# A change to a kernel

A Trainium2 kernel in Tile. Each change is traced through the code before it is run; then its result is given, and at the end why.

## The inputs

From the reference program:

~~~python
kernel_name = 'mk_adaln_attn_ffn_d1_seqx_r4_553b1d'
~~~

The reference program's inputs, by name, type and shape:

~~~text
x: float32 [8, 512, 256]
cond_1024: float32 [8, 256]
L0_cond_Wx: float32 [256, 256]
L0_cond_Wh: float32 [256, 256]
L0_cond_b: float32 [256]
L0_attn_A_log: float32 [64]
L0_attn_D: float32 [256]
L0_attn_C_re: float32 [256, 64]
L0_attn_C_im: float32 [256, 64]
L0_attn_log_dt: float32 [256]
L0_cond2_W_f: float32 [256, 256]
L0_cond2_b_f: float32 [256]
L0_cond2_W_i: float32 [256, 256]
L0_cond2_b_i: float32 [256]
L0_cond2_W_h: float32 [256, 256]
L0_cond2_b_h: float32 [256]
L0_ffn_router_w: float32 [256, 16]
L0_ffn_router_b: float32 [16]
L0_ffn_w_gate: float32 [16, 256, 352]
L0_ffn_w_up: float32 [16, 256, 352]
L0_ffn_w_down: float32 [16, 352, 256]
L0_ffn_sw_gate: float32 [256, 352]
L0_ffn_sw_up: float32 [256, 352]
L0_ffn_sw_down: float32 [352, 256]
~~~

## The kernel

This version passes the check below. Parts that the changes do not touch are left out, as marked.

~~~python
import numpy as np
from contextlib import ExitStack
import concourse.bass as bass
import concourse.tile as tile
from concourse import mybir
from concourse.masks import make_identity
F32 = mybir.dt.float32
F32R = mybir.dt.float32r
F16 = mybir.dt.float16
I32 = mybir.dt.int32
U32 = mybir.dt.uint32
AF = mybir.ActivationFunctionType
ALU = mybir.AluOpType
AX = mybir.AxisListType
PSUM = bass.MemoryType.PSUM
DRAM = bass.MemoryType.DRAM
B, T, D = 8, 512, 256
C, L, W, NCHEAP = 16, 32, 40, 20
NS = 64
CL = 64
GP = 16
NG = 128 // GP
E, F, CAP = 16, 352, 640
CARRY_TOL = 2e-6
WARM = 16
def body(tc, A, out, dbg=None):
    nc = tc.nc
    dbg = dbg or {}
    with ExitStack() as es:
        const = es.enter_context(tc.tile_pool(name="const", bufs=1))
        dram = es.enter_context(tc.tile_pool(name="dram", bufs=1, space=DRAM))
        ident = const.tile([128, 128], F32, name="ident")
        make_identity(nc, ident)
        idh = const.tile([128, 128], F16, name="idh")
        nc.vector.tensor_copy(idh, ident)
        h0T = const.tile([128, 2, B], F32, name="h0T")
        slab = es.enter_context(tc.tile_pool(name="slab", bufs=1))
# ... lines 38 to 41 left out
        if "x1" in dbg:
            nc.sync.dma_start(dbg["x1"].rearrange("(k p) b t -> p k b t", p=128), x1)
            return
        stage_ffn(tc, A, es, ident, h0T, x1, slab, dram, out, dbg)
def carry_differs(nc, pool, pt, ident, s0, end):
    df = pool.tile([128, 2, 120], F32, tag="df", name="df", bufs=1)
    nc.vector.tensor_tensor(df, s0[:, :, 8:128], end[:, :, 0:120], ALU.subtract)
    mx = pool.tile([128, 1], F32, tag="mx", name="mx", bufs=1)
    nc.vector.tensor_reduce(mx, df.rearrange("p k n -> p (k n)"), AX.X, ALU.max, apply_absolute_value=True)
    p = pt.tile([128, 512], F32, tag="pt", name="p")
    nc.tensor.transpose(p[0:1, 0:128], mx, ident)
    m1 = pool.tile([1, 1], F32, tag="m1", name="m1", bufs=1)
    nc.vector.tensor_reduce(m1, p[0:1, 0:128], AX.X, ALU.max)
    flag = pool.tile([1, 1], I32, tag="flag", name="flag", bufs=1)
    nc.vector.tensor_scalar(flag, m1, CARRY_TOL, None, ALU.is_gt)
    return flag
def stage_rnn_conv(tc, A, es, ident, idh, h0T, slab, dram, dbg):
    nc = tc.nc
    xp = es.enter_context(tc.tile_pool(name="xp", bufs=1))
    x32 = xp.tile([128, 2, L, 128], F32, name="x32")
    tabs = es.enter_context(tc.tile_pool(name="tabs", bufs=1))
    tw = es.enter_context(tc.tile_pool(name="tw", bufs=1))
    cst = es.enter_context(tc.tile_pool(name="cst", bufs=1))
    pt = es.enter_context(tc.tile_pool(name="pt", bufs=1, space=PSUM))
    NB = 3
    tab = [tabs.tile([128, 6, 2, GP * NS], F16, name=f"tab{i}") for i in range(NB)]
    xw = slab.tile([128, L, 2, 2, 128], F16, tag="A", name="xw")
    H = slab.tile([128, 2, T, 2, B], F16, tag="B", name="H")
    NA = W - L
    order = list(range(L - NA, L)) + list(range(0, L - NA))
    S = 256.0
    with ExitStack() as r:
        wk = r.enter_context(tc.tile_pool(name="wk", bufs=2))
        wp = r.enter_context(tc.tile_pool(name="wp", bufs=1))
        pr = r.enter_context(tc.tile_pool(name="pr", bufs=2, space=PSUM))
        pw = r.enter_context(tc.tile_pool(name="pw", bufs=3, space=PSUM))
# ... lines 78 to 82 left out
        wz = tw.tile([128, 256], F16, tag="t2", name="wz")
        nc.vector.memset(wz, 0.0)
        pz = pt.tile([128, 512], F32, tag="pt", name="pz")
        for _ in range(WARM):
            nc.tensor.matmul(pz[:, 0:256], wz[:, 0:128], wz, start=True, stop=True)
        def weight(nm, q, tag):
            w = tw.tile([128, 2, 256], F32, tag=tag, name="w")
            q.dma_start(w, A[nm].rearrange("(k p) n -> p k n", p=128))
            hi = wp.tile([128, 2, 256], F16, name="hi" + nm)
            lo = wp.tile([128, 2, 256], F16, name="lo" + nm)
            nc.vector.tensor_scalar(hi, w, S, None, ALU.mult)
            nc.vector.scalar_tensor_tensor(lo, w, S, hi, ALU.mult, ALU.subtract)
            return hi, lo
        wxh, wxl = weight("L0_cond_Wx", nc.scalar, "t1")
        bias = wp.tile([128, 2], F32, name="bias")
# ... lines 98 to 100 left out
        s0 = wp.tile([128, 2, 128], F32, name="s0")
        end = wp.tile([128, 2, 128], F32, name="end")
        def xprep():
            for g in range(L // 4):
                t0 = order[g * 4]
                xh = wk.tile([128, 2, 512], F16, tag="xh", name="xh")
                xl = wk.tile([128, 2, 512], F16, tag="xl", name="xl")
                for k in range(2):
                    xf = x32[:, k, t0:t0 + 4, :].rearrange("p t n -> p (t n)")
                    nc.vector.tensor_copy(xh[:, k, :], xf)
                    nc.vector.tensor_tensor(xl[:, k, :], xf, xh[:, k, :], ALU.subtract)
                yield
                for m in range(2):
                    p = pw.tile([128, 512], F32, tag="pw", name="pw")
                    seq = [(w, x, k) for (w, x) in ((wxh, xh), (wxl, xh), (wxh, xl)) for k in range(2)]
                    for n, (w, x, k) in enumerate(seq):
                        nc.tensor.matmul(p, w[:, k, m * 128:(m + 1) * 128], x[:, k, :], start=(n == 0), stop=(n == 5))
                    pv = p.rearrange("p (t n) -> p t n", t=4)
                    hi, lo = xw[:, t0:t0 + 4, 0, m, :], xw[:, t0:t0 + 4, 1, m, :]
                    nc.scalar.activation(hi, pv, AF.Identity, bias=bias[:, m:m + 1])
                    nc.vector.scalar_tensor_tensor(lo, pv, bias[:, m:m + 1], hi, ALU.add, ALU.subtract)
                    yield
        def state(full):
            st = []
            for z in range(2):
                hs = wk.tile([128, 2, 2, 64], F16, tag=f"hs{z}", name="hs")
                st.append((hs[:, 0], hs[:, 1], wk.tile([128, 2, 64], F32, tag=f"hf{z}", name="hf", bufs=1) if full else None))
            return st
        def state_H(t):
            st = []
            for z in range(2):
                hl = []
                for q in range(2):
                    o = H[:, q, L - 1 - t, :, :]
                    hl.append(bass.AP(tensor=o.tensor, offset=o.offset + (C - 1 - z * 8) * L * 16,
                                      ap=[list(o.ap[0]), [8, 2], [-16 * L, 8], [1, 8]]))
                st.append((hl[0], hl[1], wk.tile([128, 2, 64], F32, tag=f"hf{z}", name="hf", bufs=1)))
            return st
        pmm = InOrder(tc, nc.tensor.matmul)
        def lanes(v, lo):
            return v[:, :, lo:64] if len(v.shape) == 3 else v
        def step(tau, coff, hin, cheap, dst, keep=None):
            for z in range(2):
                lo, n = max(coff - z * 64, 0), 64 - max(coff - z * 64, 0)
                x0 = z * 64 + lo - coff
                ps = pr.tile([128, 2, 64], F32, tag=f"pr{z}", name="ps")
                seq = [(m, idh, xw[:, tau, q, m, x0:x0 + n]) for q in range(1 if cheap else 2) for m in range(2)]
                if hin is not None:
                    for w, q in [(whh, 0)] if cheap else [(whh, 0), (whl, 0), (whh, 1)]:
                        seq += [(m, w[:, k, m * 128:(m + 1) * 128], lanes(hin[z][q], lo)[:, k]) for k in range(2) for m in range(2)]
                for c, (m, w, v) in enumerate(seq):
                    pmm(ps[:, m, lo:64], w, v, start=(c == 0), stop=(c >= len(seq) - 2), skip_group_check=True)
                hi, low, hf = dst[z]
                like = lambda v: v.rearrange("p k (c b) -> p k c b", b=B) if len(hi.shape) == 4 else v
                nc.scalar.activation(lanes(hi, lo), like(ps[:, :, lo:64]), AF.Tanh, scale=1 / S)
                if hf is not None:
                    hv = keep[:, :, z * 64 + lo:z * 64 + 64] if keep is not None else hf[:, :, lo:64]
                    nc.scalar.activation(hv, ps[:, :, lo:64], AF.Tanh, scale=1 / S)
                    nc.vector.tensor_tensor(lanes(low, lo), like(hv), lanes(hi, lo), ALU.subtract)
        def main_phase(side=None):
            st = state(False)
            for z in range(2):
                src = s0[:, :, z * 64:(z + 1) * 64]
                nc.vector.tensor_copy(st[z][0], src)
                nc.vector.tensor_tensor(st[z][1], src, st[z][0], ALU.subtract)
            for t in range(L):
                nx = state_H(t)
                step(t, 0, st, False, nx, end if t == L - 1 else None)
                st = nx
                if side is not None:
                    side(t)
        prep = xprep()
        for _ in range(3):
            next(prep)
        tables = None
        steps = [(L - NA + w, 16) for w in range(NA)] + [(w, 8) for w in range(L)]
        st = None
        for n, (tau, coff) in enumerate(steps):
            next(prep, None)
            if n == 0:
                whh, whl = weight("L0_cond_Wh", nc.scalar, "t2")
            if n == 4:
                tables = s4d_tables(tc, A, cst, pt, ident, tab, dram)
                table_values, place = tables[0:2]
            if n > 4 and n % 10 == 5 and n // 10 < NB:
                hl = table_values(n // 10, tw, True)
                if n > 10:
                    nc.gpsimd.memset(tab[n // 10].rearrange("p a h n -> p (a h n)").bitcast(F32), 0.0)
                place(n // 10, hl, tab[n // 10])
            nx = state(n + 1 >= NCHEAP)
            if n == NA - 1:
                nc.vector.tensor_copy(nx[0][0][:, :, 8:16], h0T)
            step(tau, coff, st, n < NCHEAP, nx, s0 if n == len(steps) - 1 else None)
            st = nx
        nc.vector.tensor_copy(s0[:, :, 0:8], h0T)
        table_values, place, dec, mask = tables
        hl3 = []
        main_phase(lambda t: hl3.append(table_values(3, tw, True)) if t == 2 else None)
        flag = carry_differs(nc, wk, pt, ident, s0, end)
        fv = nc.values_load(flag[0:1, 0:1], min_val=0, max_val=1)
        with tc.If(fv > 0):
# ... lines 202 to 204 left out
    if "u" in dbg:
        uo = dbg["u"]
        for hl in range(2):
            for k in range(2):
                nc.sync.dma_start(uo[hl, k * 128:(k + 1) * 128], H[:, hl, :, k])
        return None
    U = slab.tile([128, 128, 2, 64], F16, tag="A", name="U")
    with ExitStack() as r:
        pu = r.enter_context(tc.tile_pool(name="pu", bufs=4, space=PSUM))
        n = 0
        for b in range(B):
            for hl in range(2):
                pp = pu.tile([128, 8, 128], F16, tag="pu", name="pp")
# ... lines 218 to 221 left out
                if n % 2 == 0:
                    nc.scalar.copy(U[:, :, hl, b * 8:(b + 1) * 8], src)
                else:
                    nc.vector.tensor_copy(U[:, :, hl, b * 8:(b + 1) * 8], src)
                n += 1
    Y = U.rearrange("p q l n -> p q (l n)").bitcast(F32)
    with ExitStack() as r:
        pg = r.enter_context(tc.tile_pool(name="pg", bufs=2, space=PSUM))
        py = r.enter_context(tc.tile_pool(name="py", bufs=2, space=PSUM))
        cw = r.enter_context(tc.tile_pool(name="cw", bufs=2))
        tw2 = r.enter_context(tc.tile_pool(name="tw2", bufs=1))
        t3 = slab.tile([128, 6, 2, GP * NS], F16, tag="B", name="t3")
        tab = tab + [t3]
        NB += 1
        fl = lambda t: t.rearrange("p q b c -> p (q b c)")
        nc.vector.memset(t3[:, 0:3], 0.0)
        nc.gpsimd.memset(t3[:, 3:6], 0.0)
        place(3, hl3[0], t3)
        vals = {4: table_values(4, tw2, False), 5: table_values(5, tw, False)}
        for g in range(NG * 2):
# ... lines 242 to 245 left out
            G = pg.tile([128, 8, 64], F32, tag="pg", name="G")
            Yp = py.tile([128, 8, 8, 8], F32, tag="py", name="Yp")
# ... lines 248 to 250 left out
            dm = cw.tile([128, 8, 8, 8], F32, tag="dm", name="dm")
            nc.gpsimd.tensor_tensor(dm, dec[:, g * 8:g * 8 + 8].unsqueeze(2).unsqueeze(3).broadcast_to([128, 8, 8, 8]),
                                    mask.unsqueeze(1).unsqueeze(1).broadcast_to([128, 8, 8, 8]), ALU.mult)
            S_ = cw.tile([128, 8, 8, 8], F32, tag="S", name="S")
            nc.vector.tensor_tensor_scan(fl(S_), fl(dm), G.rearrange("p q n -> p (q n)"), 0.0, ALU.mult, ALU.add)
            R = cw.tile([128, 2, 8, 8, 7], F16, tag="R", name="R")
            Sv = S_.rearrange("p q b c -> p (q b) c")[:, :, 0:7]
            Rv = R.rearrange("p l q b c -> p l (q b) c")
            nc.scalar.copy(Rv[:, 0], Sv)
            nc.vector.tensor_tensor(Rv[:, 1], Sv, Rv[:, 0], ALU.subtract)
            for q in range(8):
                yv = Yp[:, q].rearrange("p b c -> p (b c)")
                for n, (a, l) in enumerate(((0, 0), (1, 0), (0, 1))):
                    nc.tensor.matmul(yv, tv[:, a, q], U[:, g * 8 + q, l, :], start=(q == 0 and n == 0), stop=False, skip_group_check=True)
            for q in range(8):
                for n, (a, l) in enumerate(((0, 0), (1, 0), (0, 1))):
                    nc.tensor.matmul(Yp[:, q, :, 1:8], qv[:, a, q], R[:, l, q], start=False, stop=(n == 2), skip_group_check=True)
            nc.scalar.copy(Y[:, g * 8:(g + 1) * 8, :], Yp.rearrange("p q b c -> p q (b c)"))
            if z == 1 and gg + NB < NG:
                place(gg + NB, vals.pop(gg + NB), tb)
                if gg + NB + 2 < NG:
                    vals[gg + NB + 2] = table_values(gg + NB + 2, tw if gg % 2 else tw2, False)
        x1 = slab.tile([128, 2, B, T], F32, tag="B", name="x1")
        px = r.enter_context(tc.tile_pool(name="px", bufs=3, space=PSUM))
        xv = x32.rearrange("p k t (c r b) -> p k b c r t", r=2, b=B)
        for b in range(B):
            for c4 in range(2):
                p = px.tile([128, 4, 2, 64], F32, tag="px", name="p")
                for j in range(4):
                    nc.tensor.transpose(p[:, j].rearrange("p h t -> p (h t)"), Y[:, :, b * 8 + c4 * 4 + j], ident)
                for k in range(2):
                    nc.vector.tensor_tensor(
                        x1[:, k, b, c4 * 256:(c4 + 1) * 256].rearrange("p (c r t) -> p c r t", c=4, r=2),
                        p[:, :, k, :].rearrange("p c (r t) -> p c r t", r=2),
                        xv[:, k, b, c4 * 4:c4 * 4 + 4], ALU.add)
    return x1
def s4d_tables(tc, A, cst, pt, ident, tab, dram):
    nc = tc.nc
    dtp = cst.tile([128, 128], F32, name="dtp")
    dtrow = cst.tile([128, 128], F32, name="dtrow")
    arow = cst.tile([128, NS], F32, name="arow")
    acol = cst.tile([128, 1], F32, name="acol")
    ct = cst.tile([128, 128], F32, name="ct")
    dcol = cst.tile([128, 2], F32, name="dcol")
# ... lines 295 to 306 left out
    dec = cst.tile([128, 128], F32, name="dec")
    nc.scalar.activation(dec, dta, AF.Exp, scale=-float(CL))
    tcol = cst.tile([128, NS], F32, name="tcol")
    nc.gpsimd.iota(tcol, [[1, NS]], base=1, channel_multiplier=0, allow_small_or_imprecise_dtypes=True)
    ri = cst.tile([128, 1], I32, name="ri")
    nc.gpsimd.iota(ri, [[0, 1]], base=0, channel_multiplier=1)
    nc.vector.tensor_scalar(ri, ri, 1, None, ALU.arith_shift_right)
    scol = cst.tile([128, 1], F32, name="scol")
    nc.vector.tensor_copy(scol, ri)
    nc.vector.tensor_scalar(scol, scol, -1.0, None, ALU.mult)
    ones2 = cst.tile([128, 2], F16, name="ones2")
# ... lines 318 to 320 left out
    mask = cst.tile([128, 8], F32, name="mask")
    nc.vector.memset(mask, 1.0)
    nc.vector.memset(mask[:, 0:1], 0.0)
    clear = lambda t: t.rearrange("p a h n -> p (a h n)").bitcast(F32)
    nc.gpsimd.memset(clear(tab[0]), 0.0)
    k0 = cst.tile([128, 2], F32, name="k0")
    one2 = cst.tile([128, 2], F32, name="one2")
    nc.vector.tensor_copy(one2, ones2)
    p = pt.tile([128, 512], F32, tag="pt", name="p")
    nc.tensor.matmul(p[:, 0:2], ct, one2, start=True, stop=True)
    nc.vector.tensor_tensor(k0, p[:, 0:2], dcol, ALU.add)
    k0hl = cst.tile([128, 2, 2], F16, name="k0hl")
    nc.vector.tensor_copy(k0hl[:, 0, :], k0)
    nc.vector.tensor_tensor(k0hl[:, 1, :], k0, k0hl[:, 0, :], ALU.subtract)
    KR = 2 * CL + 1
    kd = dram.tile([NG, 2, 2, KR, GP], F16, name="kd")
# ... lines 337 to 340 left out
    def table_values(g, tw, early):
        f2 = lambda v: v.rearrange("p a b -> p (a b)")
        sub = nc.gpsimd.tensor_tensor if early else nc.vector.tensor_tensor
        cp = nc.vector.tensor_copy if early else nc.scalar.copy
        hl = tw.tile([128, 4, GP * NS], F16, tag="hl", name="hl")
        h4 = hl.rearrange("p a (n q) -> p a n q", q=GP)
        for z in range(2):
            ps = slice(g * GP + z * 8, g * GP + z * 8 + 8)
            bp = lambda v: v[:, ps].unsqueeze(1).broadcast_to([128, NS, 8])
            bn = lambda v: v.unsqueeze(2).broadcast_to([128, NS, 8])
            ph, pl, qh, ql = (h4[:, a, :, z * 8:z * 8 + 8] for a in range(4))
            t2 = tw.tile([128, NS, 8], F32, tag="t2", name="t2")
# ... lines 353 to 355 left out
            cp(qh, t2)
            sub(ql, t2, qh, ALU.subtract)
        pk = pt.tile([128, GP, 2], F32, tag="pt", name="pk")
        qv = hl.rearrange("p a (t q) -> p a q t", q=GP)
# ... lines 360 to 362 left out
        kh = tw.tile([CL, 2, 2, GP], F16, tag="kh", name="kh")
        pkv = pk[0:CL].rearrange("p q h -> p h q")
        nc.vector.tensor_copy(kh[:, :, 0, :], pkv)
        nc.vector.tensor_tensor(kh[:, :, 1, :], pkv, kh[:, :, 0, :], ALU.subtract)
        nc.sync.dma_start(kd[g, :, :, CL + 1:KR, :].rearrange("h l t q -> t (h l) q"), kh.rearrange("p h l q -> p (h l) q"))
        for z in range(2):
            ps = slice(g * GP + z * 8, g * GP + z * 8 + 8)
            ph, pl = (h4[:, a, :, z * 8:z * 8 + 8] for a in range(2))
            t1 = tw.tile([128, NS, 8], F32, tag="t1", name="t1")
# ... lines 372 to 374 left out
            cp(ph, t1)
            sub(pl, t1, ph, ALU.subtract)
        return hl
    def place(g, hl, dst):
        for h in range(2):
            nc.sync.dma_start(dst[h::2, 0:2, h, :], hl[h::2, 0:2])
            nc.sync.dma_start(dst[h * 64:(h + 1) * 64, 2:4, h, :], hl[h * 64:(h + 1) * 64, 2:4])
            sl = kd[g, h, 0].rearrange("t q -> (t q)")[0:CL * GP]
            ap = bass.AP(tensor=sl.tensor, offset=sl.offset + GP, ap=[[GP, 64], [KR * GP, 2], [1, CL * GP]])
            nc.sync.dma_start(dst[h::2, 4:6, h, :], ap)
    return table_values, place, dec, mask
class InOrder:
    def __init__(self, tc, fn, last=None):
        self.tc, self.fn, self.last = tc, fn, last if last is not None else []
    @classmethod
    def joined(cls, other, fn):
        return cls(other.tc, fn, other.last)
    def __call__(self, *args, **kw):
        ins = self.fn(*args, **kw)
        if self.last:
            self.tc.add_manual_dep(ins.ins, self.last.pop().ins.name, mybir.DependencyInfo(mybir.DependencyClass.NoSync, mybir.DependencyReason.DATA),
                                   reason="table sets of ScalarE in turn")
        self.last.append(ins)
        return ins
def split_r(copy, tt, hi, lo, src):
    copy(hi, src)
    tt(lo, src, hi.bitcast(F32), ALU.subtract)
def stage_mlp(nc, fg, wg, wu, wd):
    r = [fg.tile([128, 2, F], F32, tag=tag, name="r") for tag in "fg"] + [fg.tile([128, 3, 256], F32, tag="f", name="r")]
    for t, w in zip(r, (wg, wu)):
        nc.sync.dma_start(t, w.rearrange("(k p) f -> p k f", p=128))
    nc.sync.dma_start(r[2][:, 0:2, :], wd[0:256, :].rearrange("(k p) d -> p k d", p=128))
    nc.sync.dma_start(r[2][0:96, 2, :], wd[256:352, :])
    return r
def weight_tiles(wsp):
    return ([wsp.tile([128, 2, 2, F], F32R, tag=t, name=t) for t in ("gh", "gl")]
            + [wsp.tile([128, 3, 256], F32R, tag=t, name=t) for t in ("dh", "dl")])
def split_mlp(r, W, copy, tt):
    gh, gl, dh, dl = W
    for gu in range(2):
        for k in range(2):
            split_r(copy, tt, gh[:, k, gu], gl[:, k, gu], r[gu][:, k])
            yield
    for n, k in ((128, slice(0, 2)), (96, slice(2, 3))):
        split_r(copy, tt, dh[:n, k], dl[:n, k], r[2][:n, k])
        yield
def prep_mlp(nc, fg, wsp, wg, wu, wd):
    W = weight_tiles(wsp)
    for _ in split_mlp(stage_mlp(nc, fg, wg, wu, wd), W, nc.scalar.copy, nc.vector.tensor_tensor):
        pass
    return W
FCH = ((0, 128), (128, 128), (256, 96))
def gate_up(nc, pgu, wk, W, xh, xl, n, acth, actl, o0, q, tags, side=None):
    gh, gl = W[0], W[1]
    for j, (f0, fw) in enumerate(FCH):
        pq = []
        for gu in range(2):
            p = pgu.tile([128, 512], F32, tag=tags[gu], name="p")
            c = 0
            for k in range(2):
                for (w, x) in ((gh, xh), (gl, xh), (gh, xl)):
                    q.mm(p[:fw, :n], w[:, k, gu, f0:f0 + fw], x[:, k, :], start=(c == 0), stop=(c == 5))
                    c += 1
            pq.append(p)
        sg = wk.tile([128, 512], F32, tag="sg", name="sg")
        q.act(sg[:fw, :n], pq[0][:fw, :n], AF.Silu)
        ac = sg
        q.tt(ac[:fw, :n], sg[:fw, :n], pq[1][:fw, :n], ALU.mult)
        q.copy(acth[:fw, j, o0:o0 + n], ac[:fw, :n])
        q.tt(actl[:fw, j, o0:o0 + n], ac[:fw, :n], acth[:fw, j, o0:o0 + n].bitcast(F32), ALU.subtract)
        if side:
            side(j)
class Free:
    def __init__(self, nc, act=None):
        self.mm, self.tp = nc.tensor.matmul, nc.tensor.transpose
        self.act, self.copy, self.tt = act or nc.scalar.activation, nc.scalar.copy, nc.vector.tensor_tensor
class Queues:
    def __init__(self, tc):
        nc = tc.nc
        self.mm = InOrder(tc, nc.tensor.matmul)
        self.tp = InOrder.joined(self.mm, nc.tensor.transpose)
        self.act = InOrder(tc, nc.scalar.activation)
        self.copy = InOrder.joined(self.act, nc.scalar.copy)
        self.tt = InOrder(tc, nc.vector.tensor_tensor)
        self.pool = InOrder(tc, nc.gpsimd.indirect_dma_start)
def down(mm, p, W, acth, actl, o0, stop):
    dh, dl = W[2], W[3]
    c = 0
    for j, (f0, fw) in enumerate(FCH):
        for (a, w) in ((acth, dh), (acth, dl), (actl, dh)):
            mm(p, a[:fw, j, o0:o0 + 128], w[:fw, j, :], start=(c == 0), stop=(stop and c == 8))
            c += 1
NT = B * T // 128
TRASH = B * T
def stage_ffn(tc, A, es, ident, h0T, x1, slab, dram, out, dbg):
    nc = tc.nc
    wsp = es.enter_context(tc.tile_pool(name="wsp", bufs=1))
    fg = es.enter_context(tc.tile_pool(name="fg", bufs=4))
    cs = es.enter_context(tc.tile_pool(name="cs2", bufs=1))
    hidT = slab.tile([128, 2, B, T], F32, tag="A", name="hidT")
    hidd = dram.tile([TRASH + 128, D], F32, name="hidd")
    rw = cs.tile([128, 2, E], F32, name="rw")
    nc.sync.dma_start(rw, A["L0_ffn_router_w"].rearrange("(k p) e -> p k e", p=128))
    rb = cs.tile([128, E], F32, name="rb")
    nc.gpsimd.dma_start(rb, A["L0_ffn_router_b"].partition_broadcast(128))
    ioh = cs.tile([128, 128], F16, name="ioh")
    nc.gpsimd.iota(ioh, [[1, 128]], base=0, channel_multiplier=0, allow_small_or_imprecise_dtypes=True)
    ioe = cs.tile([128, E], F32, name="ioe")
    nc.gpsimd.iota(ioe, [[1, E]], base=0, channel_multiplier=0, allow_small_or_imprecise_dtypes=True)
    pcol = cs.tile([128, 1], F32, name="pcol")
    nc.gpsimd.iota(pcol, [[0, 1]], base=0, channel_multiplier=1, allow_small_or_imprecise_dtypes=True)
    tri = cs.tile([128, 128], F16, name="tri")
    nc.vector.tensor_scalar(tri, ioh, pcol, None, ALU.is_gt)
    ones = cs.tile([128, 128], F16, name="ones")
    nc.vector.memset(ones, 1.0)
    p2048 = cs.tile([128, 1], F32, name="p2048")
    nc.vector.tensor_scalar(p2048, pcol, 2048.0, None, ALU.add)
    tokv = cs.tile([128, NT], F32, name="tokv")
    nc.gpsimd.iota(tokv[:, 0:NT // 2], [[128, NT // 2]], base=-2048, channel_multiplier=1, allow_small_or_imprecise_dtypes=True)
    nc.gpsimd.iota(tokv[:, NT // 2:NT], [[128, NT // 2]], base=1, channel_multiplier=1, allow_small_or_imprecise_dtypes=True)
    one32 = cs.tile([128, 1], F32, name="one32")
    nc.vector.memset(one32, 1.0)
    one32 = one32.broadcast_to([128, T])
    acc = cs.tile([128, E], F16, name="acc")
    nc.vector.memset(acc, 0.0)
    with tc.tile_pool(name="zp", bufs=1) as zp:
        zrow = zp.tile([128, D], F32, name="zrow")
# ... lines 502 to 504 left out
    idx = cs.tile([128, E * CAP // 128], I32, name="idx")
    wsl = cs.tile([128, E * CAP // 128], F32, name="wsl")
    arms = cs.tile([1, E], I32, name="arms")
    with ExitStack() as s2:
        W0 = _gates_and_shared(tc, A, s2, ident, h0T, x1, hidT, hidd, out, cs, fg, wsp,
                          (rw, rb, ioh, ioe, p2048, tri, ones, tokv, one32, acc, idx, wsl, arms), dbg)
    if "hidT" in dbg:
        nc.sync.dma_start(dbg["hidT"].rearrange("(k p) b t -> p k b t", p=128), hidT)
        return
    _experts(tc, A, ident, hidd, out, fg, wsp, slab, W0, idx, wsl, arms)
def _gates_and_shared(tc, A, es, ident, h0T, x1, hidT, hidd, out, cs, fg, wsp, K, dbg):
    nc = tc.nc
    rw, rb, ioh, ioe, p2048, tri, ones, tokv, one32, acc, idx, wsl, arms = K
    GROUPS = [(0,), (1, 2), (3, 4), (5, 6), (7,)]
    gwp = es.enter_context(tc.tile_pool(name="gwp", bufs=1))
    onp = es.enter_context(tc.tile_pool(name="onp", bufs=1))
    sm = es.enter_context(tc.tile_pool(name="sm", bufs=1))
    wk = es.enter_context(tc.tile_pool(name="wk2", bufs=1))
    wk2 = es.enter_context(tc.tile_pool(name="wk3", bufs=2))
    swp = es.enter_context(tc.tile_pool(name="swp", bufs=1))
    pg = es.enter_context(tc.tile_pool(name="pg2", bufs=4, space=PSUM))
    pd = es.enter_context(tc.tile_pool(name="pd", bufs=2, space=PSUM))
    prt = es.enter_context(tc.tile_pool(name="prt", bufs=1, space=PSUM))
    pmap = es.enter_context(tc.tile_pool(name="pmap", bufs=1, space=PSUM))
    gw = {}
    for nm in "fih":
        hi = gwp.tile([128, 2, 256], F32R, name="gwh" + nm)
        lo = gwp.tile([128, 2, 256], F32R, name="gwl" + nm)
        tmp = fg.tile([128, 2, 256], F32, tag="g", name="gtmp")
        nc.sync.dma_start(tmp, A["L0_cond2_W_" + nm].rearrange("(k p) h -> p k h", p=128))
        for k in range(2):
            split_r(nc.scalar.copy, nc.vector.tensor_tensor, hi[:, k], lo[:, k], tmp[:, k])
        gw[nm] = (hi, lo)
    gb = gwp.tile([128, 3, 2], F32, name="gb")
    for j, nm in enumerate("fih"):
        nc.sync.dma_start(gb[:, j, :], A["L0_cond2_b_" + nm])
    SW = []
    mp = pmap.tile([128, 240], F32, name="mp")
    fl = lambda t: t.rearrange("p a b -> p (a b)")
    tact = InOrder(tc, nc.scalar.activation)
    tload = InOrder.joined(tact, nc.scalar.preload_act_table_set)
    state = {}
    def gates_a(b):
        xh = wk2.tile([128, 2, T], F32R, tag="xh", name="xh")
        xl = wk2.tile([128, 2, T], F32R, tag="xl", name="xl")
        nc.scalar.copy(xh, x1[:, :, b, :])
        nc.gpsimd.tensor_tensor(xl, x1[:, :, b, :], xh.bitcast(F32), ALU.subtract)
        def mm(nm, m):
            p = pg.tile([128, T], F32, tag="pg", name="p")
            hi, lo = gw[nm]
            c = 0
            for (w, x) in ((hi, xh), (lo, xh), (hi, xl)):
                for k in range(2):
                    nc.tensor.matmul(p, w[:, k, m * 128:(m + 1) * 128], x[:, k, :], start=(c == 0), stop=(c == 5))
                    c += 1
            return p
        f = fg.tile([128, 2, T], F32, tag="f", name="f")
        g = fg.tile([128, 2, T], F32, tag="g", name="g")
# ... lines 563 to 570 left out
    def gates_b1(bs):
        for b in bs:
            f, g = state[b]
            tact(fl(g), fl(g), AF.Ln)
            tact(fl(f), fl(f), AF.Ln)
        for b in bs:
            f, g = state[b]
            for m in range(2):
                nc.gpsimd.tensor_tensor(f[:, m], f[:, m], g[:, m], ALU.subtract)
                nc.vector.tensor_tensor_scan(f[:, m], one32, f[:, m], 0.0, ALU.mult, ALU.add)
                nc.gpsimd.tensor_tensor(g[:, m, 1:T], g[:, m, 1:T], f[:, m, 0:T - 1], ALU.add)
    def gates_b2(bs):
        for b in bs:
            f, g = state[b]
            i = hidT[:, :, b, :]
            for m in range(2):
                tact(g[:, m], g[:, m], AF.Exp, bias=f[:, m, T - 1:T], scale=-1.0)
                nc.vector.tensor_tensor(i[:, m], i[:, m], g[:, m], ALU.mult)
                nc.vector.tensor_tensor_scan(g[:, m], one32, i[:, m], 0.0, ALU.mult, ALU.add)
            tact(fl(f), fl(f), AF.Exp)
            for m in range(2):
                nc.vector.scalar_tensor_tensor(i[:, m], f[:, m], h0T[:, m, b:b + 1], g[:, m], ALU.mult, ALU.add)
            del state[b]
    def hid_rows(b):
        for z in range(2):
            pq = pd.tile([128, 2, 2, 128], F32, tag="pt", name="pq")
            for j in range(2):
                for k in range(2):
                    nc.tensor.transpose(pq[:, j, k], hidT[:, k, b, (2 * z + j) * 128:(2 * z + j + 1) * 128], ident)
            ht = wk.tile([128, 2, 256], F32, tag="ht", name="ht")
            nc.scalar.copy(ht.rearrange("p j d -> p (j d)"), pq.rearrange("p j k d -> p (j k d)"))
            r0 = b * T + z * 256
            nc.sync.dma_start(hidd[r0:r0 + 256, :].rearrange("(j p) d -> p j d", p=128), ht)
    def route1(bs):
        NJ = 4 * len(bs)
        lp = prt.tile([128, NJ, E], F32, tag="lp", name="lp")
# ... lines 607 to 609 left out
        lg = sm.tile([128, NJ, E], F32, tag="lg", name="lg", bufs=2)
        nc.vector.tensor_tensor(lg, lp, rb.unsqueeze(1).broadcast_to([128, NJ, E]), ALU.add)
        mx = sm.tile([128, NJ, 8], F32, tag="mx", name="mx")
        mi = sm.tile([128, NJ, 8], U32, tag="mi", name="mi")
        for j in range(NJ):
            nc.vector.max(mx[:, j], lg[:, j])
            nc.vector.max_index(mi[:, j], mx[:, j], lg[:, j])
        nc.vector.tensor_tensor(lg, lg, mx[:, :, 0:1].broadcast_to([128, NJ, E]), ALU.subtract)
        pv = sm.tile([128, NJ, 2], F32, tag="pv", name="pv", bufs=2)
        nc.vector.tensor_tensor(pv, mx[:, :, 0:2], mx[:, :, 0:1].broadcast_to([128, NJ, 2]), ALU.subtract)
        ix = sm.tile([128, NJ, 2], F32, tag="ix", name="ix")
        nc.vector.tensor_copy(ix, mi[:, :, 0:2])
        oh = sm.tile([128, NJ * 2, E], F32, tag="oh", name="oh")
        nc.vector.tensor_tensor(oh, fl(ix).unsqueeze(2).broadcast_to([128, NJ * 2, E]),
                                ioe.unsqueeze(1).broadcast_to([128, NJ * 2, E]), ALU.is_equal)
        ohs = sm.tile([128, NJ, E], F16, tag="ohs", name="ohs")
        ov = oh.rearrange("p (j k) e -> p j k e", k=2)
        nc.vector.tensor_tensor(ohs, ov[:, :, 0], ov[:, :, 1], ALU.add)
        pp = prt.tile([128, NJ, E], F32, tag="lp", name="pp")
# ... lines 629 to 632 left out
        tot = sm.tile([128, E], F32, tag="tot", name="tot")
# ... lines 634 to 637 left out
        pos = sm.tile([128, NJ * 2], F32, tag="pos", name="pos")
        nc.vector.tensor_reduce(pos, oh, AX.X, ALU.add)
        ge = sm.tile([128, NJ * 2], F32, tag="ge", name="ge")
        nc.vector.tensor_scalar(ge, pos, CAP - 0.5, 20480.0, ALU.is_gt, ALU.mult)
        nc.vector.tensor_tensor(pos, pos, ge, ALU.add)
        nc.vector.scalar_tensor_tensor(pos, fl(ix), float(CAP), pos, ALU.mult, ALU.add)
        si = sm.tile([128, 2, NJ * 2], I32, tag="si", name="si")
        nc.vector.tensor_copy(si[:, 0], pos)
        nc.vector.tensor_scalar(si[:, 1], si[:, 0], 7, None, ALU.arith_shift_right)
        nc.vector.tensor_scalar(si[:, 0], si[:, 0], 127, None, ALU.bitwise_and)
        sf = sm.tile([128, 2, NJ * 2], F16, tag="sf", name="sf", bufs=2)
        nc.vector.tensor_copy(sf, si)
        return lg, pv, sf
    def route2(bs, st):
        lg, pv, sf = st
        NJ = 4 * len(bs)
        tact(fl(lg), fl(lg), AF.Exp)
        tact(fl(pv), fl(pv), AF.Exp)
        z = sm.tile([128, NJ, 1], F32, tag="z", name="z")
# ... lines 657 to 663 left out
        val = sm.tile([128, NJ * 2, 3], F16, tag="val", name="val")
        nc.vector.tensor_copy(val[:, :, 0].rearrange("p (j k) -> p j k", k=2),
                              tokv[:, bs[0] * 4:bs[0] * 4 + NJ].unsqueeze(2).broadcast_to([128, NJ, 2]))
        nc.vector.tensor_copy(val[:, :, 1], fl(pv))
        nc.vector.tensor_tensor(val[:, :, 2], fl(pv), val[:, :, 1], ALU.subtract)
        QH = 4
        for z in range(NJ * 2 // QH):
            qs = slice(z * QH, (z + 1) * QH)
            a1 = onp.tile([128, QH, 128], F16, tag="a1", name="a1")
            nc.vector.tensor_tensor(a1, ioh.unsqueeze(1).broadcast_to([128, QH, 128]),
                                    sf[:, 0, qs].unsqueeze(2).broadcast_to([128, QH, 128]), ALU.is_equal)
            o1 = onp.tile([128, QH, 80], F16, tag="o1", name="o1")
            nc.vector.tensor_tensor(o1, ioh[:, 0:80].unsqueeze(1).broadcast_to([128, QH, 80]),
                                    sf[:, 1, qs].unsqueeze(2).broadcast_to([128, QH, 80]), ALU.is_equal)
            b1 = onp.tile([128, QH, 3, 80], F16, tag="b1", name="b1")
            nc.vector.tensor_tensor(b1, o1.unsqueeze(2).broadcast_to([128, QH, 3, 80]),
                                    val[:, qs].unsqueeze(3).broadcast_to([128, QH, 3, 80]), ALU.mult)
            for q in range(QH):
                nc.tensor.matmul(mp, a1[:, q], b1[:, q].rearrange("p v c -> p (v c)"), start=(bs[0] == 0 and z == 0 and q == 0),
                                 stop=(bs[-1] == B - 1 and z == NJ * 2 // QH - 1 and q == QH - 1))
    def shared(b):
        hh = wk2.tile([128, 2, T], F32R, tag="xh", name="hh")
        hl = wk2.tile([128, 2, T], F32R, tag="xl", name="hl")
        nc.scalar.copy(hh, hidT[:, :, b, :])
        nc.vector.tensor_tensor(hl, hidT[:, :, b, :], hh.bitcast(F32), ALU.subtract)
        acth = wk2.tile([128, 3, T], F32R, tag="acth", name="acth")
        actl = wk2.tile([128, 3, T], F32R, tag="actl", name="actl")
        gate_up(nc, pg, wk2, SW, hh, hl, T, acth, actl, 0, Free(nc, tact), ("pg", "pg"))
        nc.gpsimd.tensor_tensor(x1[:, :, b, :], x1[:, :, b, :], hidT[:, :, b, :], ALU.add)
        for z in range(2):
            y = wk.tile([128, 2, 256], F32, tag="y", name="y")
            p = pd.tile([128, 2, 256], F32, tag="pt", name="p")
            for j in range(2):
                t0 = (2 * z + j) * 128
                tmm = InOrder(tc, nc.tensor.matmul) if j == 0 else tmm
                down(tmm, p[:, j], SW, acth, actl, t0, True)
                for k in range(2):
                    tmm(p[:, j, k * 128:(k + 1) * 128], x1[:, k, b, t0:t0 + 128], ident, start=False, stop=True, skip_group_check=True)
            nc.scalar.copy(y.rearrange("p j d -> p (j d)"), p.rearrange("p j d -> p (j d)"))
            r0 = b * T + z * 256
            nc.sync.dma_start(out[r0:r0 + 256, :].rearrange("(j p) d -> p j d", p=128), y)
    LNEXP = "natural_log_exp_and_others"
    rt = {}
    n = len(GROUPS)
    def gates(g):
        for b in GROUPS[g]:
            gates_a(b)
    def hidden(g):
        gates_b2(GROUPS[g])
        if g + 1 < n:
            gates_b1(GROUPS[g + 1])
        if g:
            route2(GROUPS[g - 1], rt.pop(g - 1))
        rt[g] = route1(GROUPS[g])
        for b in GROUPS[g]:
            hid_rows(b)
# ... lines 720 to 739 left out
    t0 = cs.tile([128, 80], F32, name="t0")
    t1 = cs.tile([128, 80], F32, name="t1")
# ... lines 742 to 748 left out
    ct = prt.tile([128, 2, 80], F32, tag="lp", name="ct")
    nc.tensor.matmul(ct[0:1, 0, 0:E], ones[:, 0:1], acc, start=True, stop=True)
    arm = cs.tile([1, E, NBK - 1], F32, name="arm")
    for z in range(NBK - 1):
        nc.vector.tensor_scalar(arm[:, :, z], ct[0:1, 0, 0:E], 128.5 + 128 * z, None, ALU.is_gt)
    armf = cs.tile([1, E], F32, name="armf")
# ... lines 755 to 757 left out
    pool_q = nc.gpsimd.indirect_dma_start
    rows = []
    for e in range(2):
        rows.append(row_tiles(fg))
        for j in range(NBK):
            gather(pool_q, hidd, idx, e * NBK + j, rows[e][j])
    for b in late + list(GROUPS[-1]):
        shared(b)
    return W0, rows, pool_q
NBK = CAP // 128
PRI = 1000
def row_tiles(fg):
    ra = fg.tile([128, 4, D], F32, tag="f", name="ra")
    rb = fg.tile([128, D], F32, tag="g", name="rb")
    return [ra[:, j] for j in range(4)] + [rb]
def gather(pool_q, hidd, idx, blk, row):
    pool_q(out=row, out_offset=None, in_=hidd[:, :],
           in_offset=bass.IndirectOffsetOnAxis(ap=idx[:, blk:blk + 1], axis=0))
AHEAD = 5
HD = 256
def _experts(tc, A, ident, hidd, out, fg, wsp, slab, W0, idx, wsl, arms):
    nc = tc.nc
    with ExitStack() as es:
        xe = es.enter_context(tc.tile_pool(name="xe", bufs=2))
        wso = es.enter_context(tc.tile_pool(name="wso", bufs=1))
        ap = es.enter_context(tc.tile_pool(name="ap", bufs=1))
        wk = es.enter_context(tc.tile_pool(name="wk4", bufs=2))
        yp = es.enter_context(tc.tile_pool(name="yp", bufs=6))
        gp = es.enter_context(tc.tile_pool(name="gp", bufs=AHEAD * NBK))
        pgu = es.enter_context(tc.tile_pool(name="pgu2", bufs=2, space=PSUM))
        pd = es.enter_context(tc.tile_pool(name="pd2", bufs=2, space=PSUM))
        ptt = es.enter_context(tc.tile_pool(name="ptt2", bufs=2, space=PSUM))
        def to_channels(rows, q):
            xh = xe.tile([128, 2, CAP], F32R, tag="xh", name="xh")
            xl = xe.tile([128, 2, CAP], F32R, tag="xl", name="xl")
            for j in range(NBK):
                p = ptt.tile([128, 2, 128], F32, tag="pt", name="p")
                for k in range(2):
                    q.tp(p[:, k, :], rows[j][:, k * 128:(k + 1) * 128], ident)
                sl = slice(j * 128, (j + 1) * 128)
                q.copy(xh[:, :, sl], p)
                q.tt(xl[:, :, sl], p, xh[:, :, sl].bitcast(F32), ALU.subtract)
                yield xh, xl
        def stage(e):
            return stage_mlp(nc, fg, *(A["L0_ffn_w_" + nm][e] for nm in ("gate", "up", "down"))) if e < E else None
        def third():
            n = (2 * 2 * F, 3 * 256)
            w = slab.tile([128, 2 * sum(n)], F32R, tag="A", name="w3")
            o = (0, n[0], 2 * n[0], 2 * n[0] + n[1], 2 * sum(n))
            v = [w[:, o[i]:o[i + 1]] for i in range(4)]
            return [t.rearrange("p (k g f) -> p k g f", k=2, g=2) for t in v[:2]] + [t.rearrange("p (k d) -> p k d", k=3) for t in v[2:]]
        def tiles(e):
            return third() if e % 3 == 2 else weight_tiles((wsp, wso)[e % 3])
        W0, rows, pool_q = W0
        free = Free(nc)
        def ask(e, j, fn):
            if e < E and j < NBK:
                gather(fn, hidd, idx, e * NBK + j, rows[e][j])
        _, arm = nc.values_load_multi_w_load_instructions(arms[0:1, :], min_val=0, max_val=NBK - 1)
        for x in to_channels(rows[0], free):
            pass
        Ws = {0: W0, 1: tiles(1)}
        for _ in split_mlp(stage(1), Ws[1], free.copy, free.tt):
            pass
        staged = stage(2)
        for e in range(2, AHEAD):
            rows.append([gp.tile([128, D], F32, tag="rows", name="r") for _ in range(NBK)])
            for j in range(NBK):
                ask(e, j, pool_q)
        for e in range(E):
            xh, xl = x
            W = Ws.pop(e)
            act = [[ap.tile([128, 3, n], F32R, tag=f"act{z}{h}", name="act") for h in range(2)] for z, n in enumerate((HD, CAP - HD))]
            def up(c0, c1, q, side=None):
                z = c0 >= HD
                gate_up(nc, pgu, wk, W, xh[:, :, c0:c1], xl[:, :, c0:c1], c1 - c0, act[z][0], act[z][1], c0 - HD * z, q, ("gu0", "gu1"), side)
            def block(j, q):
                z = j * 128 >= HD
                p = pd.tile([128, 256], F32, tag="pd", name="p")
                down(q.mm, p, W, act[z][0], act[z][1], j * 128 - HD * z, True)
                y = yp.tile([128, D], F32, tag="y", name="y")
                blk = e * NBK + j
                q.act(y, p, AF.Copy, scale=wsl[:, blk:blk + 1])
                q.pool(out=out[:, :], out_offset=bass.IndirectOffsetOnAxis(ap=idx[:, blk:blk + 1], axis=0),
                       in_=y, in_offset=None, compute_op=ALU.add)
            q = Queues(tc)
            turn = to_channels(rows[e + 1], q) if e + 1 < E else iter(())
            def side(j):
                nonlocal x
                for _ in range((1, 2, 2)[j]):
                    x = next(turn, x)
            up(0, HD, q, side)
            now, staged = staged, stage(e + 3)
            if e + 2 < E:
                Ws[e + 2] = tiles(e + 2)
            if e + AHEAD < E:
                rows.append([gp.tile([128, D], F32, tag="rows", name="r") for _ in range(NBK)])
            for z in tc.Switch({nc.tensor.engine: arm[e], nc.scalar.engine: arm[e], nc.vector.engine: arm[e], nc.gpsimd.engine: arm[e]}, NBK):
                q = Queues(tc)
                sp = split_mlp(now, Ws[e + 2], q.copy, q.tt) if e + 2 < E else iter(())
                if z > 1:
                    next(sp, None)
                    next(sp, None)
                    up(HD, (z + 1) * 128, q)
                ask(e + AHEAD, 0, q.pool)
                for j in range(z + 1):
                    block(j, q)
                    next(sp, None)
                    ask(e + AHEAD, j + 1, q.pool)
                for j in range(z + 2, NBK):
                    ask(e + AHEAD, j, q.pool)
                for _ in sp:
                    pass
_INS = ['x', 'cond_1024', 'L0_cond_Wx', 'L0_cond_Wh', 'L0_cond_b', 'L0_attn_A_log', 'L0_attn_D', 'L0_attn_C_re',
        'L0_attn_log_dt', 'L0_cond2_W_f', 'L0_cond2_b_f', 'L0_cond2_W_i', 'L0_cond2_b_i', 'L0_cond2_W_h',
        'L0_cond2_b_h', 'L0_ffn_router_w', 'L0_ffn_router_b', 'L0_ffn_w_gate', 'L0_ffn_w_up', 'L0_ffn_w_down',
        'L0_ffn_sw_gate', 'L0_ffn_sw_up', 'L0_ffn_sw_down']
def laid_out(inputs):
    r = {k: np.asarray(inputs[k]) for k in _INS}
    r["x"] = r["x"].reshape(B, C, L, D).transpose(3, 2, 1, 0).reshape(D, L, C * B)
    r["cond_1024"] = r["cond_1024"].reshape(B, 2, 128).transpose(2, 1, 0)
    r["L0_attn_C_re"] = r["L0_attn_C_re"].reshape(2, 128, NS).transpose(0, 2, 1).reshape(128, 128)
    for nm in ("L0_cond_b", "L0_attn_D", "L0_cond2_b_f", "L0_cond2_b_i", "L0_cond2_b_h"):
        r[nm] = r[nm].reshape(2, 128).T
    for nm in ("L0_cond2_W_f", "L0_cond2_W_i", "L0_cond2_W_h"):
        r[nm] = r[nm].T
    return {k: np.ascontiguousarray(v) for k, v in r.items()}
def kernel(**inputs):
    import concourse.bacc as bacc
# ... lines 887 to 889 left out
    for name, a in laid_out(inputs).items():
        arrays[f"in_{name}_dram"] = a
        aps[name] = nc.dram_tensor(f"in_{name}_dram", a.shape, mybir.dt.from_np(a.dtype), kind="ExternalInput").ap()
    out = nc.dram_tensor("out_dram", (B * T + 128, D), F32, kind="ExternalOutput").ap()
    with tile.TileContext(nc, schedule_with_timeline_sim=True) as tc:
        body(tc, aps, out)
    r = run_bass_kernel_spmd(nc, [arrays], core_ids=[0])
    return r.results[0]["out_dram"][:B * T].reshape(B, T, D)
~~~

## The check

Each version is built for the chip and then run in the instruction-level simulator with its race detector on. The run must end, and the outputs must be finite and agree with the reference within bounds. A version can fail by a data race, a semaphore race, a deadlock, NaN or inf, wrong values, a read of memory that it has not written, or a refusal by the build. The simulator fills memory that was never written with NaN and refuses most reads of bytes that still belong to an earlier tile. Tile gives a tile its slot at its first write; tiles of one tag take their slots in the order in which the code first writes them, while other ready work may be reordered; a deadlock over slots is found when the kernel is built. The race detector takes semaphore waits and drains, with what follows from them, as order. Queue order serves between TensorE's matmuls and transposes, except in the row-tile case below; on another engine it does not order a compute instruction's write after an earlier compute instruction's read, whatever the distance. It also counts as data races, when nothing orders them, two engines on one PSUM bank and 32-partition quadrant, reads included; two matmuls from different row tiles of one tiling mode into one bank and quadrant; and two Pool instructions in which different Q7 cores both read or both write the same 16 partitions, the cores being counted from each operand's start partition. A wait on an engine's compute instruction covers its earlier compute instructions. Most reads of SBUF or PSUM bytes last written under another tensor's name are refused, padding included.

## Change 1, to the kernel above

~~~diff
--- before.py
+++ after.py
@@ -787,17 +787,15 @@
         pgu = es.enter_context(tc.tile_pool(name="pgu2", bufs=2, space=PSUM))
         pd = es.enter_context(tc.tile_pool(name="pd2", bufs=2, space=PSUM))
         ptt = es.enter_context(tc.tile_pool(name="ptt2", bufs=2, space=PSUM))
-        def to_channels(rows, q):
-            xh = xe.tile([128, 2, CAP], F32R, tag="xh", name="xh")
-            xl = xe.tile([128, 2, CAP], F32R, tag="xl", name="xl")
-            for j in range(NBK):
-                p = ptt.tile([128, 2, 128], F32, tag="pt", name="p")
-                for k in range(2):
-                    q.tp(p[:, k, :], rows[j][:, k * 128:(k + 1) * 128], ident)
-                sl = slice(j * 128, (j + 1) * 128)
-                q.copy(xh[:, :, sl], p)
-                q.tt(xl[:, :, sl], p, xh[:, :, sl].bitcast(F32), ALU.subtract)
-                yield xh, xl
+        def xtiles():
+            return [xe.tile([128, 2, CAP], F32R, tag=t, name=t) for t in ("xh", "xl")]
+        def to_channels(x, j, row, q):
+            p = ptt.tile([128, 2, 128], F32, tag="pt", name="p")
+            for k in range(2):
+                q.tp(p[:, k, :], row[:, k * 128:(k + 1) * 128], ident)
+            xh, xl = (t[:, :, j * 128:(j + 1) * 128] for t in x)
+            q.copy(xh, p)
+            q.tt(xl, p, xh.bitcast(F32), ALU.subtract)
         def stage(e):
             return stage_mlp(nc, fg, *(A["L0_ffn_w_" + nm][e] for nm in ("gate", "up", "down"))) if e < E else None
         def third():
@@ -814,8 +812,9 @@
             if e < E and j < NBK:
                 gather(fn, hidd, idx, e * NBK + j, rows[e][j])
         _, arm = nc.values_load_multi_w_load_instructions(arms[0:1, :], min_val=0, max_val=NBK - 1)
-        for x in to_channels(rows[0], free):
-            pass
+        x = xtiles()
+        for j in range(NBK):
+            to_channels(x, j, rows[0][j], free)
         Ws = {0: W0, 1: tiles(1)}
         for _ in split_mlp(stage(1), Ws[1], free.copy, free.tt):
             pass
@@ -841,12 +840,15 @@
                 q.pool(out=out[:, :], out_offset=bass.IndirectOffsetOnAxis(ap=idx[:, blk:blk + 1], axis=0),
                        in_=y, in_offset=None, compute_op=ALU.add)
             q = Queues(tc)
-            turn = to_channels(rows[e + 1], q) if e + 1 < E else iter(())
-            def side(j):
-                nonlocal x
-                for _ in range((1, 2, 2)[j]):
-                    x = next(turn, x)
-            up(0, HD, q, side)
+            last = e + 1 == E
+            nx = None if last else xtiles()
+            if last:
+                up(0, 128, q)
+                up(128, HD, q)
+                block(0, q)
+            else:
+                up(0, HD, q, lambda j: [to_channels(nx, t, rows[e + 1][t], q) for t in (range(j, NBK, 3) if e == 0 else range(j, min(j + 1, 2)))])
+            x = nx
             now, staged = staged, stage(e + 3)
             if e + 2 < E:
                 Ws[e + 2] = tiles(e + 2)
@@ -854,13 +856,23 @@
                 rows.append([gp.tile([128, D], F32, tag="rows", name="r") for _ in range(NBK)])
             for z in tc.Switch({nc.tensor.engine: arm[e], nc.scalar.engine: arm[e], nc.vector.engine: arm[e], nc.gpsimd.engine: arm[e]}, NBK):
                 q = Queues(tc)
+                if last:
+                    for j in range(2, z + 1):
+                        to_channels((xh, xl), j, rows[e][j], q)
+                    for j in range(2, z + 1):
+                        up(j * 128, (j + 1) * 128, q)
+                        block(j - 1, q)
+                    if z:
+                        block(z, q)
+                    continue
                 sp = split_mlp(now, Ws[e + 2], q.copy, q.tt) if e + 2 < E else iter(())
-                if z > 1:
-                    next(sp, None)
-                    next(sp, None)
-                    up(HD, (z + 1) * 128, q)
                 ask(e + AHEAD, 0, q.pool)
+                for j in range(2, z + 1) if e > 1 else ():
+                    to_channels((xh, xl), j, rows[e][j], q)
                 for j in range(z + 1):
+                    if j == 1 and z > 1:
+                        next(sp, None)
+                        up(HD, (z + 1) * 128, q)
                     block(j, q)
                     next(sp, None)
                     ask(e + AHEAD, j + 1, q.pool)
~~~

### Trace

1. Hunks in order.
- Hunk 1: `to_channels` becomes a per-block function; `xtiles()` allocates tags `xh`, `xl` of pool `xe` (bufs=2, [128, 2, 640] F32R); PSUM tag `pt` of `ptt` keeps its shape.
- Hunk 2: expert 0's five blocks are converted with `free`.
- Hunk 3: `nx = xtiles()`; the `side` callback converts all five blocks of expert 1 at e=0, later only blocks 0 and 1; e=15 runs two 128-wide `up` calls and `block(0, q)` before the Switch.
- Hunk 4: inside the arms, blocks 2..z of `rows[e]` are converted for e>1; `up(HD, ...)` moves to j=1; e=15 gets its own arm body ending in `continue`. Tags touched: `f`, `g` of `fg` (bufs=4), `rows` of `gp` (bufs=25), `pt`, `gu0`, `gu1`, `pd`, `act`.

2. Who writes each column of `xh`/`xl` before it is read? `gate_up` calls `side(j)` for j=0,1,2. At e=0, `range(j, 5, 3)` gives {0,3}, {1,4}, {2}: expert 1 is complete. At e≥1, `range(j, min(j + 1, 2))` gives {0}, {1}, {}: columns 0:256, exactly what `up(0, HD)` reads next trip. In arm z with e>1, `range(2, z + 1)` writes columns 256:(z+1)·128 and `up(HD, (z + 1) * 128, q)` reads that range. At e=0 and e=1 the loop is `()`, and those tiles are already full. `xh, xl = x` runs at the loop top, so the arm writes the current expert's tiles, not `nx`.

3. Slots of `xe`. Tile x[e+1] is first written during `up(0, HD)` of trip e and takes the slot of x[e−1], whose last access lies in Switch e−1. Live at once: x[e] and x[e+1], two of two slots. At e=15 `nx` is None, so nothing further is requested.

4. Slots of `gp`: do the longer-lived rows overflow 25? `rows[e]` now lives until Switch e, not trip e−1. Before the loop rows 2, 3, 4 take 15 slots; Switch 0 writes `rows[5]` (20), Switch 1 `rows[6]` (25). Switch 2 writes `rows[7]` while blocks 2..4 of `rows[2]` are read in the same Switch. Blocks 0 and 1 of `rows[2]` were read only in trip 1's `side`, so two slots are free on entry: live are 3 + 20 = 23, and five new tiles are wanted, 28 in total.

5. That exceeds 25 unless slots are released within the arm. The in-arm order for z=4: `ask(7, 0)` (free slot), conversions of blocks 2, 3, 4 of `rows[2]`, then `ask(7, 1)` after `block(0)`, `ask(7, 2)` after `block(1)`, and so on. By program order blocks 2..4 are read before `ask(7, 2)`. For z=0 nothing reads them, and `ask(7, 0)`, `ask(7, 1)`, then `range(2, 5)` fill all five.

6. The question is whether a tile read in some arm can be released before the Switch ends. A conditional block is scheduled as one discrete unit whose instructions are not interleaved with those outside, and a tile's release depends on all of its accessors. Blocks 2..4 of `rows[2]` were allocated and written outside this Switch (before the loop) and have accessors in several arms: block 2 in arms 2, 3, 4, block 4 in arm 4 only. A release after all accessors can stand only after the Switch, since arm 0 and arm 4 exclude each other. The five tiles of `rows[7]` are allocated outside the Switch but first written inside it, and each needs one address valid in every arm and afterwards. In arm 0, the first traced, `ask(7, 2)` wants a third slot while blocks 2..4 of `rows[2]` await accessors in later arms. Only two slots are free.

7. Does the passing code need in-Switch reuse? There `rows[e+1]` is fully read in trip e's `side`, before Switch e. At Switch 2 the live rows are 4, 5, 6 (15) plus `rows[7]` (5): 20 of 25. The constant `AHEAD * NBK` = 25 thus carried five spare slots. Step 4's count must be rechecked against that: in the new code at Switch 2, blocks 0 and 1 of `rows[3]` have also been read, in trip 2's `side`. Live on entry: `rows[2]` blocks 2..4 (3), `rows[3]` blocks 2..4 (3), rows 4, 5, 6 (15) = 21, four free. Five are wanted: 26, corrected from 28, still one over 25.

8. The earlier Switches. Switch 0: 15 + 5 = 20. Switch 1: blocks 0, 1 of `rows[2]` are released, 18 + 5 = 23. Switch 2: 21 + 5 = 26. Middle trip e=6: 3 + 3 + 15 + 5 = 26 again. Last asking trip e=10 (`rows[15]`): 26. So from e=2 the fifth tile, `ask(7, 4)`, needs a slot held by a block of `rows[2]` that the same Switch reads. In arm 0, no instruction precedes it that would free one; the holders are released only once arms 2..4 are accounted for. Block 4 of `rows[2]` and the others therefore hold their slots through the unit that needs one more. The Trainium skill does not say how Tile releases across arms; the count itself rests on printed lines.

9. `fg` tags. `rows[0]` and `rows[1]` are read at the same points as before (pre-loop, and trip 0's `side`). `stage(e + 3)` and `split_mlp` keep their tiles; `for _ in sp` drains all six steps in every arm, leaving these lifetimes as they were.

10. Last expert. `up(0, 128)` and `up(128, HD)` write `act[0]` columns 0:128 and 128:256 (`c0 >= HD` is false, so side 0, offsets 0, 128). `block(0)` runs once, outside. Arm 4: `up` for j=2, 3, 4 writes `act[1]` offsets 0, 128, 256; blocks 1, 2, 3 follow, then `block(4)`. Arm 1: only `block(1)`. Arm 0 is empty, which `continue` allows in Python; the builder's handling is unprinted. Each block's scatter runs once.

11. PSUM and queues. `pt` now appears inside arms with two slots; banks stay 4 + 2 + 2 = 8. `q.copy` and `q.tt` read one `p`, ordered by `q.tt` reading `xh`. The `InOrder` chains follow program order, so no backward edge arises. The moved `up` at j=1 precedes `block(2)`, the first reader of `act[1]`.

12. Weighing. Indices and coverage hold on every trip. The one fault is the `rows` count: 26 tiles against 25 slots at Switch 2, independent of data and schedule, and a slot deadlock is found at build. A pass requires Tile to hand a slot over inside each arm; the riskiest access is then `ask(e + AHEAD, 4, q.pool)` over a slot of `rows[e]`, which the in-arm conversion order would support. The forecast is a slot deadlock at the build.

Verdict before the run: it deadlocks (chance of passing: 42 in 100).

### Result

The version deadlocked.

~~~text
DeadlockException: Deadlock detected!
Tile r_12527 (needed by I-12530, InstDMACopy from kernel.py::405) is waiting for a slot of tag 'g' of pool 'fg' (bufs=4); all of that tag's slots are held by r_10577, r_11228, r_11876, r_9956.
Tile r_11227 (needed by I-11230, InstDMACopy from kernel.py::405) is waiting for a slot of tag 'f' of pool 'fg' (bufs=4); all of that tag's slots are held by r_10576, r_10578, r_9955, r_9957.
Tile r_10587 (needed by I-10592, BassTileSwitchBlock from kernel.py::857) is waiting for a slot of tag 'rows' of pool 'gp' (bufs=25); only 21 of that tag's slots are held (by r_9191, r_9192, r_9193, r_9211, r_9212, r_9213, r_9229, r_9230, r_9231, r_9232, r_9233, r_9345, r_9346, r_9347, r_9348, r_9349, r_9966, r_9967, r_9968, r_9969, r_9970), but this control-flow block can't start until as many are free as its body uses.
If the tiles on a line above must be live at the same time, raise bufs= for their tag or give some of them another tag.
  line 906, in kernel: with tile.TileContext(nc, schedule_with_timeline_sim=True) as tc:
~~~

## Trying a fix

Step 8 found it: at Switch 2 the message's 21 held slots of tag `rows` plus five new tiles exceed `bufs=25`. The block at line 857 never starts, so the `f` and `g` waits follow. A twenty-sixth slot keeps the deferred conversions and all five gathers.

~~~diff
--- before.py
+++ after.py
@@ -784,5 +784,5 @@
         wk = es.enter_context(tc.tile_pool(name="wk4", bufs=2))
         yp = es.enter_context(tc.tile_pool(name="yp", bufs=6))
-        gp = es.enter_context(tc.tile_pool(name="gp", bufs=AHEAD * NBK))
+        gp = es.enter_context(tc.tile_pool(name="gp", bufs=AHEAD * NBK + 1))
         pgu = es.enter_context(tc.tile_pool(name="pgu2", bufs=2, space=PSUM))
         pd = es.enter_context(tc.tile_pool(name="pd2", bufs=2, space=PSUM))
~~~

Every Switch from e=2 to e=10 enters with 21 tiles held and wants five, so 26 slots suffice. The new slot costs 1 KiB per partition; the printed pools sum to roughly 205 KiB of about 208, so it likely fits, though left-out lines make that uncertain. A second fault may lie in the last expert's empty arm 0 or in `pt` inside the arms. Passing is more likely than not. Chance of passing: 77 in 100.

The patched version passed the check.

The pass confirms that one more slot lets every Switch start, that the pools still fit and that the empty arm 0 builds; the patched version was not run on a chip. It cures the fault, adds no order and gives up only 1 KiB per partition. The try's space sum covered only the printed tiles. Block 2 could instead be converted in `side` rather than in the arms, an untried mend that gives back part of the deferral.

## Why change 1 failed

The deciding rule comes from the message: a control-flow block can't start until as many slots are free as its body uses. A slot that is still held at entry therefore cannot be handed over inside an arm, and the slots next due for release need this very Switch to run. Before the change, `side` had read all of `rows[e + 1]` before Switch e, so no block's own reads held a `rows` slot at its entry.

On a chip. The build stops while the instructions are being ordered, so no program exists and nothing reaches a chip.

The trace in hindsight. The forecast was right. Step 7 decided it, and step 8's totals from Switch 0 to the last asking trip hold. Step 4's "28 in total" was false; the value is 26, corrected in step 7. Some of its other counts were false too: 21 tiles are live on entry to Switch 2, not 23, and Switch 1 reaches 23, not 25. Step 6's "Only two slots are free" was false: four are, so the shortfall is one slot. Steps 6 and 8 placed the wait at a single gather, `ask(7, 2)` and `ask(7, 4)`; the message places it at the Switch block itself. Step 12's remark that the in-arm conversion order would support a handover holds at most in arms 2 to 4, since arms 0 and 1 convert nothing. Step 6 inferred, without a printed rule, that slots held at entry are not handed over inside a Switch; the message settles that doubt, kept open in step 12. Step 10's empty arm rested on unprinted builder behaviour; the patched version keeps that arm and passes, so it builds.

To carry over. When a change moves reads of pooled tiles into a `tc.Switch` or other control-flow block, recount that tag at block entry: tiles still held, including those the block itself reads, plus the slots its body takes for tiles that hold none yet must fit within `bufs`. Tiles that outlive the block, as the five new rows do, need a slot each; tiles that the body both writes and finishes with can share slots once the block runs, as the five `pd` tiles of arm 4 share two.
